# A change to a kernel

A Trainium2 kernel in raw Bass. Each change is traced through the code before it is run; then its result is given, and at the end why.

## The inputs

The reference program's inputs, by name, type and shape:

~~~text
x: float32 [4, 1024, 256]
ctx_1024: float32 [4, 77, 256]
mask_Bx1xSxS2_ff0: float32 [4, 1, 1024, 77]
L0_xattn_ln1_g: float32 [256]
L0_xattn_ln1_b: float32 [256]
L0_xattn_ln2_g: float32 [256]
L0_xattn_ln2_b: float32 [256]
L0_xattn_ln3_g: float32 [256]
L0_xattn_ln3_b: float32 [256]
L0_xattn_a1_wq: float32 [256, 256]
L0_xattn_a1_wk: float32 [256, 256]
L0_xattn_a1_wv: float32 [256, 256]
L0_xattn_a1_wo: float32 [256, 256]
L0_xattn_a1_bo: float32 [256]
L0_xattn_a2_wq: float32 [256, 256]
L0_xattn_a2_wk: float32 [256, 256]
L0_xattn_a2_wv: float32 [256, 256]
L0_xattn_a2_wo: float32 [256, 256]
L0_xattn_a2_bo: float32 [256]
L0_xattn_ff_w1: float32 [256, 2048]
L0_xattn_ff_b1: float32 [2048]
L0_xattn_ff_w2: float32 [1024, 256]
L0_xattn_ff_b2: float32 [256]
L0_xattn_d_q1: float32 [1]
L0_xattn_d_k1: float32 [1]
L0_xattn_d_v1: float32 [1]
L0_xattn_d_w1: float32 [1]
L0_xattn_d_q2: float32 [1]
L0_xattn_d_k2: float32 [1]
L0_xattn_d_v2: float32 [1]
L0_xattn_d_w2: float32 [1]
L1_xattn_ln1_w: float32 [256]
L1_xattn_ln2_w: float32 [256]
L1_xattn_Wq: float32 [256, 1024]
L1_xattn_Wk: float32 [256, 256]
L1_xattn_Wv: float32 [256, 256]
L1_xattn_Wo: float32 [1024, 256]
L1_xattn_Wgate: float32 [256, 1024]
L1_xattn_Wup: float32 [256, 1024]
L1_xattn_Wdown: float32 [1024, 256]
~~~

## The kernel

This version passes the check below. Parts that the changes do not touch are left out, as marked.

~~~python
from contextlib import ExitStack
import concourse.bass as bass
from concourse import mybir
F32 = mybir.dt.float32
BF16 = mybir.dt.bfloat16
I8 = mybir.dt.int8
I16 = mybir.dt.int16
U8 = mybir.dt.uint8
ALU = mybir.AluOpType
ACT = mybir.ActivationFunctionType
AX = mybir.AxisListType
B, S, D, M = 4, 1024, 256, 77
T = B * S
H = 16
DH = 16
HD, KV = 64, 4
P = 128
DC = D // P
CH = 512
NT = CH // P
U = T // CH
FF = 1024
FC = FF // P
HP = 80
HALF = 8 * HP
KT = S // P
HU = 8
ROWT = HU * KT
COLH = 2 * ROWT
# ... lines 30 to 32 left out
BM = B * M
EXP_LN_SET = 6
LN_EPS, RMS_EPS = 1e-5, 1e-6
PRE_ITEMS = [("tr", "A", 0.9, 0)] * 2 + [("q", "A", 1.8, 0)] * 2 + [("k", "A", 1.8, 0)] * 2 + [("v", "A", 1.8, 0)] * 2
TURNED = lambda name, gap=4: [(name, "A", 0.9, gap)] * 2
# ... lines 38 to 48 stand in the diff
    lo, hi = 0.1, 4.0
    for _ in range(30):
        rate = (lo + hi) / 2
        t, at, all_items = float(start), ([], []), []
        for stage, first, last in groups:
            for i in range(first, last):
                _, _, cost, gap = (PRE_ITEMS, POST_ITEMS)[stage][i]
                t += gap if i == first else 0
                if len(all_items) >= 2:
                    t = max(t, all_items[-2][2])
                at[stage].append((t, t + cost * rate, t + cost * rate + 0.5))
                all_items.append(at[stage][-1])
                t += cost * rate
# ... lines 62 to 72 stand in the diff
            out.append((0, *pre[beside[n]]))
# ... lines 74 to 80 stand in the diff
    return sum(x[1] == engine for x in items[:i + 1])
class Beside:
    def __init__(self, *parts):
        self.parts = [[float("-inf"), part] for part in parts]
    def until(self, half):
# ... lines 86 to 94 left out
class Count:
    def __init__(self, sem, per, taken):
        self.sem, self.per, self.taken = sem, per, taken
    def wait(self, eng, u, k):
        eng.wait_ge(self.sem, u * self.per + (self.per + k))
        if eng.engine in (mybir.EngineType.Pool, mybir.EngineType.SP):
            self.plain(eng)
    def plain(self, eng):
        eng.sem_inc(self.taken, 1)
def xattn_pair(nc, a, out):
    ctx = ExitStack()
    with ctx:
        def sb(name, shape, dt):
            return ctx.enter_context(nc.sbuf_tensor(name, shape, dt))
# ... lines 109 to 114 left out
        def count(name, per):
            counts.append(Count(sem(name), per, taken))
            return counts[-1]
        def dram(name, shape, dt):
            return nc.dram_tensor(name, shape, dt, kind="Internal").ap()
        q_dram = dram("q_dram", (B, H, 32, S), BF16)
        k_dram = dram("k_dram", (B, H, 32, S), BF16)
        v_dram = dram("v_dram", (T, D), BF16)
# ... lines 123 to 129 left out
        wq, wk, wv, wo = (weight("a1_w" + x, D, D) for x in "qkvo")
        wq2, wo2 = weight("a2_wq", D, D), weight("a2_wo", D, D)
# ... lines 132 to 139 left out
        raw = sb("raw", [P, 8], F32)
        inv = sb("inv", [P, 8], F32)
        der = sb("der", [P, 8], F32)
        DQ1, DK1, DV1, DW1, DQ2, DK2, DV2, DW2 = range(8)
        AL1, NIA1, LNW1, SHIFT1, OSC1, AL2, OSC2 = range(7)
        eps_half = sb("eps_half", [P, NT], F32)
        QM = sb("QM", [P, 4, S], BF16)
        KC = sb("KC", [P, 2, S], BF16)
        VB = sb("VB", [P, KT, P], BF16)
# ... lines 149 to 158 left out
        xa = sb("xa", [P, NT, D], F32)
# ... lines 160 to 164 left out
        qkv = sb("qkv", [P, 6, CH], BF16)
        x = sb("x", [P, NT, D], F32)
        xn = sb("xn", [P, NT, D], F32)
# ... lines 168 to 174 left out
        q2T = sb("q2T", [P, 2, CH], BF16)
        mask = sb("mask", [P, NT, M], F32)
        rope = sb("rope", [P, 2, CH], F32)
        K2 = sb("K2", [P, 4, QW], BF16)
# ... lines 179 to 188 stand in the diff
        pT = sb("pT", [P, 5, CH], F32)
        pTb = pT[:].bitcast(BF16).rearrange("p c (a n) -> p (c a) n", a=2)
        hid = sb("hid", [P, FC, CH], F32)
        qc, qs = hid[:, 0:4, :], hid[:, 4:8, :]
        rowps = [pb(f"rowps{i}", [P, S], F32) for i in range(2)]
# ... lines 194 to 200 left out
        wk2, wv2 = sc[:].rearrange("p a h k -> p (a h k)")[:, 0:2 * D].rearrange("p (c n) -> p c n", c=2), VW[:, 0:2, :]
        Wk, Wv = VW[:, 2:4, :], VW[:, 4:6, :]
        Wo64 = hid[0:HD, :, :].rearrange("p c (a n) -> p (c a) n", a=2)
# ... lines 204 to 207 left out
        v1T = pp[0:HD, :, 0:BM]
        k28, v28 = q28[:, :, 0:BM], q8[:].rearrange("p a n -> p (a n)")[0:M, :].rearrange("p (b n) -> p b n", b=B)
        k2b = q2T[:, :, 0:BM]
        v2b = qkv[0:M, 0:2, :].rearrange("p a (b n) -> p (a b) n", b=2)
        vws = rope[0:M, :, :].rearrange("p a (h n) -> p a h n", h=2)
        ones = qkv[:, 3:6, :].rearrange("p a n -> p (a n)")
# ... lines 214 to 227 left out
        a_bn = count("a_bn", 1)
        a_stats = count("a_stats", 1)
        a_rstd = count("a_rstd", 3)
        a_normed = count("a_normed", 1)
        a_filled = count("a_filled", len(PRE_ITEMS))
        a_emptied = count("a_emptied", len(PRE_ITEMS))
        a_bf16 = count("a_bf16", 6)
        qkv_out = count("qkv_out", 96)
        k_in = [count(f"k{i}_in", 16) for i in range(2)]
        q_in = [count(f"q{i}_in", 32) for i in range(4)]
        v_in = count("v_in", 16)
        row_filled = count("row_filled", ROWT)
        row_max = count("row_max", ROWT)
        row_bias = count("row_bias", ROWT)
        row_exp = count("row_exp", ROWT)
        log_sum = count("log_sum", HU)
        shift_step = count("shift_step", 4 * HU)
        shift_split = count("shift_split", HU)
        shift_turned = count("shift_turned", HU)
        shift_copied = count("shift_copied", HU)
        shift_in = count("shift_in", 16 * HU)
        col_filled = count("col_filled", COLH)
        col_exp = count("col_exp", COLH)
        probs_ready = count("probs_ready", COLH)
        probs_used = count("probs_used", COLH)
        o_ready = count("o_ready", 2 * HU)
# ... lines 254 to 256 left out
        filled = count("filled", len(POST_ITEMS))
        by_act = count("by_act", emptied(POST_ITEMS, "A", 999))
        by_dve = count("by_dve", emptied(POST_ITEMS, "D", 999))
# ... lines 260 to 267 left out
        exp_ready = count("exp_ready", 16)
        recip_ready = count("recip_ready", 16)
        max_ready = count("max_ready", 8)
        rounded = count("rounded", 8)
        pads = count("pads", 2)
        probs2 = count("probs2", 16)
        gate_ready = count("gate_ready", 4)
        y_out = count("y_out", 16)
        block = ctx.enter_context(nc.Block())
# ... lines 277 to 286 stand in the diff
            a_normed.wait(sp, u, 0)
            a_filled.wait(sp, u, -6)
            sp.dma_start(xa[:], a["x"].rearrange("b s n -> (b s) n")[tok(u * CH, CH), :]
                         .rearrange("(t p) n -> p t n", p=P)).then_inc(xa_in.sem, 16)
        def pre_store(sp, u):
            b, half = u // 2, u % 2
            for i, d in ((0, q_dram), (1, q_dram), (2, k_dram), (3, k_dram)):
                yield PRE_AT[2 + i][2] + 6
                m = i % 2
                a_bf16.wait(sp, u, i + 1)
                sp.dma_start(d[bass.ds(b, 1), 8 * m:8 * m + 8, 0:DH, bass.ds(half * CH, CH)]
                             .rearrange("b h r n -> (b h) r n"), qkv[:, i, :]).then_inc(qkv_out.sem, 16)
            for i in range(2):
                yield PRE_AT[6 + i][2] + 6
                a_bf16.wait(sp, u, 5 + i)
                sp.dma_start(v_dram[tok(u * CH + i * 2 * P, 2 * P), :].rearrange("(t p) n -> p t n", p=P),
# ... lines 303 to 322 stand in the diff
            def output(i):
                h, qh, q = i // 2, i % 2, 32 * (i % 4)
                o_ready.wait(sp, u, i + 1)
                sp.dma_start(o_dram[bass.ds(octet * P + DH * h, DH), bass.ds(b * S + qh * CH, CH)],
                             OS[q:q + DH, i // 4 % 2, :]).then_inc(o_out[i % 8].sem, 16)
            for n in range(ROWT + LAG):
                beside.until(2 * n)
                if n % KT == 1 and KT < n <= ROWT + 1:
                    h = n // KT - 1
                    j, q = h % 4, 32 * ((2 * h + 1) % 4)
                    shift_copied.wait(sp, u, h + 1)
# ... lines 334 to 344 stand in the diff
                o.wait(sp, 2 * b + 1, o.per)
            by_dve.wait(sp, u, 0)
            biased.wait(sp, u, 0)
            sp.dma_start(x[:], a["x"].rearrange("b s n -> (b s) n")[tok(u * CH, CH), :]
                         .rearrange("(t p) n -> p t n", p=P)).then_inc(x_in.sem, 16)
            sp.dma_start(oT[:], o_dram[:, tok(u * CH, CH)].rearrange("(c p) n -> p c n", p=P)).then_inc(x_in.sem, 16)
            sp.dma_start(K2[:].rearrange("p a n -> p (a n)"), k2_dram[bass.ds(b, 1)].rearrange("b p n -> (b p) n")
                         ).then_inc(tables_in.sem, 16)
            sp.dma_start(V2[:], v2_dram[bass.ds(b, 1)].rearrange("b (c p) n -> p (b c) n", p=P)
                         ).then_inc(tables_in.sem, 16)
            sp.dma_start(mask[:], a["mask_Bx1xSxS2_ff0"].rearrange("b o s k -> (b o s) k")[tok(u * CH, CH), :]
                         .rearrange("(t p) k -> p t k", p=P)).then_inc(tables_in.sem, 16)
            for i, t in enumerate(("rcos", "rsin")):
                sp.dma_start(rope[:, i, :], a[t][:, bass.ds(half * CH, CH)]).then_inc(tables_in.sem, 16)
            sp.dma_start(K1[:].rearrange("p a g n -> p (a g n)"), k1_dram[bass.ds(b, 1)].rearrange("b p n -> (b p) n")
                         ).then_inc(tables_in.sem, 16)
            sp.dma_start(VW[:], vw_dram[bass.ds(b, 1)].rearrange("b (c p) n -> p (b c) n", p=P)
                         ).then_inc(tables_in.sem, 16)
        def post_store(sp, u):
            by_dve.wait(sp, u, by_dve.per)
            sp.dma_start(out.rearrange("b s n -> (b s) n")[tok(u * CH, CH), :]
                         .rearrange("(t p) n -> p t n", p=P), xn[:]).then_inc(y_out.sem, 16)
        @block.sync
        def _(sp):
            for c in counts:
                sp.sem_inc(c.sem, c.per)
# ... lines 371 to 393 left out
            for d, first in ((q_dram, 16), (k_dram, 19)):
                for r in range(first, 32, 4):
                    m = min(4, 32 - r)
                    sp.dma_start(d[:, :, r:r + m, :].rearrange("b h r n -> (b h) r n"),
                                 z16[0:64, 0:m * S]).then_inc(scratch_zero, 16)
# ... lines 399 to 401 left out
            for b in range(B):
# ... lines 403 to 405 left out
                sp.dma_start(vw_dram[b].rearrange("(h k) n -> h k n", k=HP)[:, M:HP, :],
                             z32[0:H, 0:3 * D]).then_inc(scratch_zero, 16)
# ... lines 408 to 423 left out
            for g in range(KV):
                for pos in range(2):
                    for cs, src in ((0, krot), (1, kpr)):
                        c0 = (cs * KV + g) * 2 * M + pos * M
                        sp.dma_start(k1_dram[:, HD * pos:HD * pos + HD, c0:c0 + M].rearrange("b r k -> r b k"),
                                     src[HD * (g % 2):HD * (g % 2) + HD, g // 2, :].rearrange("r (b k) -> r b k", b=B)
                                     ).then_inc(setup_placed, 16)
                        n += 1
            for i in range(B * H // 2):
                sp.wait_ge(setup_ready, 4 + i)
                sp.dma_start(vw_dram[i // 8].rearrange("(h k) n -> k h n", k=HP)[0:M, 2 * (i % 8):2 * (i % 8) + 2, :],
# ... lines 435 to 438 left out
            def step(u, pre, attn, post):
                if attn:
                    attn_load(sp, u)
                if pre:
                    pre_load(sp, u + 2)
                if post:
                    post_load(sp, u - 2)
                beside = Beside(*[pre_store(sp, u + 2)] * pre)
                if attn:
                    attn_sync(sp, u, beside)
# ... lines 449 to 458 stand in the diff
            nc.gpsimd.tensor_tensor(rsa[:], rsa[:], eps_half[:], ALU.pow).then_inc(a_rstd.sem, 2)
            yield 0.6
            qkv_out.wait(pool, u, 0)
            for i in range(6):
                yield PRE_AT[2 + i][2] + 0.2
                a_emptied.wait(pool, u, 3 + i)
                nc.gpsimd.tensor_copy(qkv[:, i, :], q8[:, i % 2, :]).then_inc(a_bf16.sem, 1)
        def post_pool(pool, u):
            step = [0]
            at = lambda name, n=0: POST_AT[item(POST_ITEMS, name, n)][2]
            def norm_scale(layer, rms):
                stats.wait(pool, u, layer + 1)
                if rms:
                    nc.gpsimd.tensor_tensor(vap[:], mvp[:, :, 0], mvp[:, :, 0], ALU.mult).then_inc(rstd.sem, 1)
                    step[0] += 1
                    rstd.wait(pool, u, step[0])
                    nc.gpsimd.tensor_tensor(vap[:], vap[:], mvp[:, :, 1], ALU.add).then_inc(rstd.sem, 1)
                    step[0] += 1
                    rstd.wait(pool, u, step[0])
                    nc.gpsimd.tensor_scalar(vap[:], vap[:], RMS_EPS, 1.0, ALU.add, ALU.mult).then_inc(rstd.sem, 1)
                else:
                    nc.gpsimd.tensor_scalar(vap[:], mvp[:, :, 1], LN_EPS, 1.0, ALU.add, ALU.mult).then_inc(rstd.sem, 1)
                step[0] += 1
                rstd.wait(pool, u, step[0])
                nc.gpsimd.tensor_tensor(rsp[:], vap[:], eps_half[:], ALU.pow).then_inc(rstd.sem, 1)
                step[0] += 1
                assert step[0] == RSTD_AT[layer]
# ... lines 486 to 495 left out
            for i in range(2):
                yield at("q2", i)
                by_act.wait(pool, u, emptied(POST_ITEMS, "A", item(POST_ITEMS, "q2", i)))
                nc.gpsimd.tensor_copy(q2T[:, i, :], q28[:, i, :]).then_inc(q2_ready.sem, 1)
            by_dve.wait(pool, u, 0)
            filled.wait(pool, u, 1)
            nc.gpsimd.memset(ppb.rearrange("p t (h k) -> p (t h) k", k=HP)[:, :, M:HP], 0.0).then_inc(pads.sem, 1)
            for n in range(8):
                t, half = n // 2, n % 2
                yield at("sc2", 2 * n + 1) + 1.3
                rounded.wait(pool, u, n + 1)
                if n == 0:
                    pads.wait(pool, u, 1)
                nc.gpsimd.tensor_copy(
                    ppb[:, t, HALF * half:HALF * half + HALF].rearrange("p (h k) -> p h k", k=HP)[:, :, 0:M], p8[:, n % 2]
                ).then_inc(probs2.sem, 1)
            yield at("wo2", 1)
# ... lines 513 to 515 left out
            yield at("ffo", 1)
            norm_scale(2, True)
            filled.wait(pool, u, item(POST_ITEMS, "o2", 0) + 1)
            nc.gpsimd.memset(pp[:].rearrange("p t (h k) -> p (t h) k", k=HP)[:, :, M:HP], 0.0).then_inc(pads.sem, 1)
            pads.wait(pool, u, 2)
# ... lines 521 to 533 stand in the diff
        def l1_probs(pool, u, n):
            hf, t = n // 4, n % 4
# ... lines 536 to 543 stand in the diff
            nc.gpsimd.memset(eps_half[:], -0.5).then_inc(setup_pool, 1)
            nc.gpsimd.memset(q8[:], 0).then_inc(setup_pool, 1)
            pool.wait_ge(setup_dve, 2)
            nc.gpsimd.tensor_scalar(vap[0:M, :], mvp[0:M, :, 1], RMS_EPS, 1.0, ALU.add, ALU.mult).then_inc(setup_pool, 1)
            pool.wait_ge(setup_pool, 3)
            nc.gpsimd.tensor_tensor(rsp[0:M, :], vap[0:M, :], eps_half[0:M, :], ALU.pow).then_inc(setup_pool, 1)
            pool.wait_ge(consts_ready, 1)
            def step(u, pre, attn, post):
                Beside(*[pre_pool(pool, u + 2)] * pre, *[post_pool(pool, u - 2)] * post).rest()
            all_steps(pool, step)
# ... lines 554 to 556 left out
        def pre_act(act, u):
            for i, (name, *_) in enumerate(PRE_ITEMS):
                yield PRE_AT[i][2]
                a_filled.wait(act, u, i + 1)
                if name == "tr":
                    nc.scalar.activation(haT[:, i, :], work[i % 2][:], ACT.Identity, bias=cols[:, 1, i:i + 1],
                                         scale=cols[:, 0, i:i + 1]).then_inc(a_emptied.sem, 1)
                    continue
                step = {"q": DQ1, "k": DK1, "v": DV1}[name]
                a_bf16.wait(act, u, i - 3)
                nc.scalar.activation(q8[:, i % 2, :], work[i % 2][:], ACT.Copy,
                                     scale=inv[:, step:step + 1]).then_inc(a_emptied.sem, 1)
        def attn_act(act, u, beside):
            def column(c):
                col_filled.wait(act, u, c + 1)
                probs_ready.wait(act, u, c - 1)
                nc.scalar.activation(Pi[:, c % 2, :], colps[:], ACT.Exp,
                                     scale=der[:, AL1:AL1 + 1]).then_inc(col_exp.sem, 1)
            for n in range(ROWT + LAG):
                c = 2 * (n - LAG)
                if n < ROWT:
                    row_bias.wait(act, u, n + 1)
                    nc.scalar.activation(rowps[n % 2][:], rowps[n % 2][:], ACT.Exp, bias=ebias[:, n:n + 1],
                                         scale=der[:, AL1:AL1 + 1], accum_out=rowsum[:, n:n + 1]).then_inc(row_exp.sem, 1)
                if c >= 0:
                    column(c)
                if n < ROWT and n % KT == KT - 1:
# ... lines 584 to 586 left out
                    nc.scalar.activation(lnsum[:], rowsum[:, n - KT + 1:n + 1], ACT.Ln).then_inc(log_sum.sem, 1)
                beside.until(2 * n)
                if c >= 0:
                    column(c + 1)
                beside.until(2 * n + 1)
        def post_act(act, u):
            k = lambda name, n=0: item(POST_ITEMS, name, n)
            at = lambda name, n=0: POST_AT[k(name, n)][2]
            def norm_out(layer, gain, bias):
                for c in range(DC):
                    i = k(f"tr{layer}", c)
                    yield POST_AT[i][2]
                    filled.wait(act, u, i + 1)
                    if bias is None:
                        nc.scalar.activation(hT[:, c, :], work[i % 2][:], ACT.Copy,
                                             scale=cols[:, gain, c:c + 1]).then_inc(by_act.sem, 1)
                    else:
                        nc.scalar.activation(hT[:, c, :], work[i % 2][:], ACT.Identity, bias=cols[:, bias, c:c + 1],
# ... lines 605 to 611 stand in the diff
                yield POST_AT[i][2]
                filled.wait(act, u, i + 1)
                nc.scalar.activation(q28[:, m, :], work[i % 2][:], ACT.Copy,
                                     scale=inv[:, DQ2:DQ2 + 1]).then_inc(by_act.sem, 1)
            for n in range(8):
                yield at("sc2", 2 * n + 1) + 1
                softmax_exp(n, der[:, AL2:AL2 + 1])
            for c in range(0, 10, 2):
                i = k("pt2", c)
                yield POST_AT[i][2]
                filled.wait(act, u, i + 1)
                nc.scalar.copy(pTb[:, c, :], work[i % 2][:, 0:CH // 2].bitcast(BF16)).then_inc(by_act.sem, 1)
            for m in range(2):
                i = k("o2", m)
                yield POST_AT[i][2]
                filled.wait(act, u, i + 1)
                nc.scalar.activation(oT[:, m, :], work[i % 2][:], ACT.Copy,
                                     scale=der[:, OSC2:OSC2 + 1]).then_inc(by_act.sem, 1)
            yield from norm_out(1, 4, 5)
            for g in range(8):
# ... lines 632 to 634 left out
                nc.scalar.activation(hid[:, g, :], work[i % 2][:], ACT.Identity,
                                     bias=b1c[:, FC + g:FC + g + 1]).then_inc(by_act.sem, 1)
            for g in (0, 4):
                by_act.wait(act, u, emptied(POST_ITEMS, "A", k("g", g + 3)))
# ... lines 639 to 641 left out
            for hf in range(2):
# ... lines 643 to 645 left out
                for c in range(0, 5, 2):
# ... lines 647 to 649 left out
                    nc.scalar.copy(pT[:, c, :], work[i % 2][:]).then_inc(by_act.sem, 1)
            yield from norm_out(3, 7, None)
            for g in range(8):
                i = k("gate", g)
                yield POST_AT[i][2]
                filled.wait(act, u, i + 1)
                nc.scalar.activation(hid[:, g, :], work[i % 2][:], ACT.Copy).then_inc(by_act.sem, 1)
            for g in (0, 4):
                by_act.wait(act, u, emptied(POST_ITEMS, "A", k("gate", g + 3)))
# ... lines 659 to 661 left out
        def _(act):
            act.wait_ge(weights_in, 16 * NLOADS)
            nc.scalar.activation(der[:, LNW1:LNW1 + 1], raw[:, DW1:DW1 + 1], ACT.Ln).then_inc(setup_act, 1)
            nc.scalar.activation(identb[:], ident[:], ACT.Copy).then_inc(setup_act, 1)
            act.wait_ge(consts_ready, 1)
            exp_ln_table(act)
            def step(u, pre, attn, post):
                beside = Beside(*[pre_act(act, u + 2)] * pre, *[post_act(act, u - 2)] * post)
                if attn:
                    attn_act(act, u, beside)
# ... lines 672 to 678 stand in the diff
            ins.then_inc(a_bn.sem, 1)
            a_bn.wait(dve, u, 1)
            a_bn.plain(dve)
# ... lines 682 to 688 stand in the diff
                ins = nc.vector.tensor_scalar(xa[:, t, :], xa[:, t, :], mva[:, t, 0:1], rsa[:, t:t + 1],
                                              ALU.subtract, ALU.mult)
            ins.then_inc(a_normed.sem, 1)
        def attn_dve(dve, u, beside):
            def column(c):
                col_exp.wait(dve, u, c + 1)
                probs_used.wait(dve, u, c - 3)
                nc.vector.tensor_scalar(Pb[:, c % 4, :], Pi[:, c % 2, :], 255.0, None, ALU.min
                                        ).then_inc(probs_ready.sem, 1)
            def output(i):
                q = 32 * (i % 4)
                probs_used.wait(dve, u, KT * (i + 1))
                o_out[i % 8].wait(dve, u, 16 * (i // 8))
                nc.vector.tensor_scalar(OS[q:q + DH, i // 4 % 2, :], outps[q:q + DH, :],
                                        der[q:q + DH, OSC1:OSC1 + 1], None, ALU.mult
                                        ).then_inc(o_ready.sem, 1)
            def biggest(n):
                row_filled.wait(dve, u, n + 1)
                nc.vector.tensor_reduce(negmax[:, n:n + 1], rowps[n % 2][:], AX.X, ALU.max, negate=True
# ... lines 708 to 756 left out
        def post_dve(dve, u):
# ... lines 758 to 760 left out
            def link(ins):
                links[0] += 1
                ins.then_inc(dve_link.sem, 1)
                dve_link.wait(dve, u, links[0])
# ... lines 765 to 768 left out
            def residual(name, dst, beside=None):
                for i in range(2):
                    yield at(name, i)
                    ps = bank(name, i)[:].rearrange("p (t n) -> p t n", t=2)
                    nc.vector.tensor_tensor(dst[:, 2 * i:2 * i + 2, :], ps, x[:, 2 * i:2 * i + 2, :], ALU.add
                                            ).then_inc(by_dve.sem, 1)
                    if i == 0 and beside:
                        beside()
                by_dve.wait(dve, u, emptied(POST_ITEMS, "D", k(name, 1)))
            def norm(layer, rms, after):
                for t in range(NT):
                    ins = nc.vector.bn_stats(stp[:, t, :], x[:, t, :])
                link(ins)
# ... lines 782 to 788 left out
                for t in range(NT):
                    if rms:
                        ins = nc.vector.tensor_scalar(xn[:, t, :], x[:, t, :], rsp[:, t:t + 1], None, ALU.mult)
                    else:
                        ins = nc.vector.tensor_scalar(xn[:, t, :], x[:, t, :], mvp[:, t, 0:1], rsp[:, t:t + 1],
                                                      ALU.subtract, ALU.mult)
# ... lines 795 to 832 stand in the diff
            biased.wait(dve, u, 2)
            yield from residual("wo2", x)
            yield from norm(1, False, at("wo2", 1))
            for i in range(8):
                yield at("a", i)
                gate_ready.wait(dve, u, 1 + i // 4)
                nc.vector.scalar_tensor_tensor(out=hid[:, i, :], in0=bank("a", i)[:], scalar=b1c[:, i:i + 1],
                                               in1=hid[:, i, :], op0=ALU.add, op1=ALU.mult).then_inc(by_dve.sem, 1)
            biased.wait(dve, u, 3)
            yield from residual("ffo", x)
            yield from norm(2, True, at("ffo", 1))
            def turn_queries(hf, beside=None):
                for m in range(4):
                    yield at(f"wq{hf}", m)
                    ps = bank(f"wq{hf}", m)
                    nc.vector.tensor_tensor(qc[:, m, :], ps[:], rope[:, 0, :], ALU.mult)
                    nc.vector.tensor_tensor(qs[:, m, :], ps[:], rope[:, 1, :], ALU.mult).then_inc(by_dve.sem, 1)
                    if m == 1 and beside:
                        beside()
# ... lines 852 to 882 stand in the diff
            for i in range(8):
                yield at("up", i)
                gate_ready.wait(dve, u, 3 + i // 4)
                nc.vector.tensor_tensor(hid[:, i, :], bank("up", i)[:], hid[:, i, :], ALU.mult).then_inc(by_dve.sem, 1)
            yield from residual("down", xn)
            assert links[0] == POST_LINKS, links[0]
        @block.vector
        def _(dve):
            links = [0]
            def link(ins):
                links[0] += 1
                ins.then_inc(setup_link, 1)
                dve.wait_ge(setup_link, links[0])
            nc.vector.memset(QM[:].rearrange("p h n -> p (h n)").bitcast(F32), 0.0).then_inc(zeroed, 1)
            nc.vector.memset(ones, 1.0).then_inc(zeroed, 1)
            dve.wait_ge(weights_in, 16 * NLOADS)
            for b in range(B):
                link(nc.vector.bn_stats(stp[0:M, b, :], ctxs[:, b, :]))
                link(nc.vector.bn_aggr(mvp[0:M, b, :], stp[0:M, b, :]))
            link(nc.vector.tensor_tensor(vap[0:M, :], mvp[0:M, :, 0], mvp[0:M, :, 0], ALU.mult))
            nc.vector.tensor_tensor(mvp[0:M, :, 1], vap[0:M, :], mvp[0:M, :, 1], ALU.add).then_inc(setup_dve, 2)
# ... lines 904 to 966 left out
            def step(u, pre, attn, post):
                beside = Beside(*[pre_dve(dve, u + 2)] * pre, *[post_dve(dve, u - 2)] * post)
                if attn:
                    attn_dve(dve, u, beside)
                beside.rest()
            all_steps(dve, step)
# ... lines 973 to 981 left out
        def project_rows(ps, src, w, i, chunks, at, filled_sem, w0=0):
            for e in range(2):
                t = 2 * i + e
                for c in range(chunks):
                    if c % 4 == 0 and (e or c):
                        yield at[0] + (at[1] - at[0]) * (e + c / chunks) / 2
                    ins = nc.tensor.matmul(ps[:, e * D:(e + 1) * D], src[:, c, t * P:(t + 1) * P], w[:, w0 + c, :],
                                           start=(c == 0), stop=(c == chunks - 1))
            ins.then_inc(filled_sem, 1)
# ... lines 991 to 1006 stand in the diff
                elif name == "v":
                    yield from project_rows(ps, haT, wv, m, DC, PRE_AT[i], a_filled.sem)
                else:
                    project_T(ps, wq if name == "q" else wk, m, haT, a_filled.sem)
        def attn_pe(pe, u, beside):
            def column(c):
# ... lines 1013 to 1017 left out
                nc.tensor.matmul(colps[:], KC[:, h // 4, kt * P:(kt + 1) * P], QM[:, j, qh * CH:(qh + 1) * CH],
                                 start=True, stop=True).then_inc(col_filled.sem, 1)
            def values(c):
                h, kt, quarter = c // 16, c % KT, 32 * (c // KT % 4)
                if c == 0:
                    v_in.wait(pe, u, 16)
                if kt == 0:
                    o_ready.wait(pe, u, c // KT - 3)
                probs_ready.wait(pe, u, c + 1)
                nc.tensor.matmul(outps[quarter:quarter + DH, :], VB[:, kt, h * DH:(h + 1) * DH], Pb[:, c % 4, :],
                                 start=(kt == 0), stop=(kt == KT - 1)).then_inc(probs_used.sem, 1)
            def row(n):
                h, t = n // KT, n % KT
                if n % (ROWT // 2) == 0:
                    k_in[h // 4].wait(pe, u, 16)
                if t == 0:
                    q_in[h % 4].wait(pe, u, 16 * (h // 4 + 1))
# ... lines 1035 to 1041 left out
            for n in range(ROWT + LAG):
# ... lines 1043 to 1049 left out
                beside.until(2 * n)
                if c > 0:
                    values(c - 1)
                if n % KT == 1 and n > KT and n // KT - 1 < HU:
                    h = n // KT - 1
# ... lines 1055 to 1057 left out
                    nc.tensor.matmul(outps[q:q + 3 * KT, 0:P], shift3[:].rearrange("p r t -> p (r t)"),
                                     identb[:], start=True, stop=True).then_inc(shift_turned.sem, 1)
                if 0 <= c + 2 < COLH:
                    column(c + 2)
                beside.until(2 * n + 1)
            values(COLH - 2)
            values(COLH - 1)
        def post_pe(pe, u, beside_pre):
            for i, (name, *_) in enumerate(POST_ITEMS):
# ... lines 1067 to 1074 stand in the diff
                sm.wait(pe, u, emptied(POST_ITEMS, POST_ITEMS[old][1], old) - (sm.per if i < 2 else 0))
                k = lambda name, n=0: item(POST_ITEMS, name, n)
                act_done = lambda name, n: by_act.wait(pe, u, emptied(POST_ITEMS, "A", k(name, n)))
                dve_done = lambda name, n: by_dve.wait(pe, u, emptied(POST_ITEMS, "D", k(name, n)))
                m = i - k(name)
                if name == "wo":
                    if m == 0:
                        x_in.wait(pe, u, 32)
                    yield from project_rows(ps, oT, wo, m, DC, at, filled.sem)
                elif name in ("tr0", "tr1", "tr2", "tr3"):
# ... lines 1085 to 1087 left out
                elif name == "q2":
                    act_done("tr0", 1)
                    project_T(ps, wq2, m, hT, filled.sem)
                elif name == "sc2":
# ... lines 1092 to 1097 left out
                elif name == "pt2":
                    if m == 0:
                        probs2.wait(pe, u, 8)
# ... lines 1101 to 1111 left out
                elif name == "wo2":
                    act_done("o2", 1)
                    yield from project_rows(ps, oT, wo2, m, DC, at, filled.sem)
# ... lines 1115 to 1119 left out
                elif name == "ffo":
                    dve_done("a", 7)
                    yield from project_rows(ps, hid, w2, m, FC, at, filled.sem)
# ... lines 1123 to 1137 left out
                elif name in ("pt0", "pt1"):
                    hf = int(name[2])
                    if m == 0:
                        probs2.wait(pe, u, 8 + 4 * hf + 4)
# ... lines 1142 to 1144 left out
                elif name in ("pv0", "pv1"):
# ... lines 1146 to 1148 left out
                    yield from project_rows(ps, pT, VW, m, 5, at, filled.sem, 5 * hf)
# ... lines 1150 to 1154 left out
                elif name == "down":
                    dve_done("up", 7)
                    yield from project_rows(ps, hid, Wdown, m, FC, at, filled.sem)
        @block.tensor
        def _(pe):
# ... lines 1160 to 1216 left out
            def step(u, pre, attn, post):
                beside = Beside(*[pre_pe(pe, u + 2, post)] * pre, *[post_pe(pe, u - 2, pre)] * post)
# ... lines 1219 to 1251 left out
~~~

## The check

Each version is built for the chip and then run in the instruction-level simulator with its race detector on. The run must end, and the outputs must be finite and agree with the reference within bounds. A version can fail by a data race, a semaphore race, a deadlock, NaN or inf, wrong values, a read of memory that it has not written, or a refusal by the build. The simulator fills memory that was never written with NaN and refuses most reads of bytes that still belong to an earlier tile.

## Change 1, to the kernel above

~~~diff
--- before.py
+++ after.py
@@ -38,11 +38,11 @@
 def rotary_turn(hf):
     return [(f"pt{hf}", "AD"[i % 2], 0.9, 3) for i in range(5)]
 POST_ITEMS = (
-    [("wo", "D", 1.8, 1)] * 2 + TURNED("tr0", 2) + [("q2", "A", 1.8, 1)] * 2 + [("sc2", "D", 0.8, 1)] * 16
+    [("wo", "D", 1.8, 3)] * 2 + TURNED("tr0") + [("q2", "A", 1.8, 1)] * 2 + [("sc2", "D", 1.6, 1)] * 16
     + [("pt2", "A", 0.4, 2), ("pt2", "D", 0.4, 2)] * 5 + [("o2", "A", 1.2, 1)] * 2 + [("wo2", "D", 1.8, 1)] * 2
-    + TURNED("tr1", 2) + [("g", "A", 1.8, 1)] * 8 + [("a", "D", 1.8, 1)] * 8 + [("ffo", "D", 7, 1)] * 2 + TURNED("tr2")
-    + [("wq0", "D", 1.8, 1)] * 4 + [("sc0", "D", 1.2, 1)] * 8 + [("wq1", "D", 1.8, 0)] * 4 + rotary_turn(0)
-    + [("sc1", "D", 1.2, 1)] * 8 + [("pv0", "D", 4.4, 0)] * 2 + rotary_turn(1) + [("pv1", "D", 4.4, 1)] * 2
+    + TURNED("tr1") + [("g", "A", 1.8, 1)] * 8 + [("a", "D", 1.8, 1)] * 8 + [("ffo", "D", 7, 1)] * 2 + TURNED("tr2")
+    + [("wq0", "D", 1.8, 1)] * 4 + [("sc0", "D", 1.8, 1)] * 8 + [("wq1", "D", 1.8, 0)] * 4 + rotary_turn(0)
+    + [("sc1", "D", 1.8, 1)] * 8 + [("pv0", "D", 4.4, 0)] * 2 + rotary_turn(1) + [("pv1", "D", 4.4, 1)] * 2
     + TURNED("tr3") + [("gate", "A", 1.8, 1)] * 8 + [("up", "D", 1.8, 1)] * 8 + [("down", "D", 7, 1)] * 2)
 assert len(PRE_ITEMS) % 2 == 0 and len(POST_ITEMS) % 2 == 0
 def places(groups, start, end):
@@ -62,11 +62,11 @@
         lo, hi = (rate, hi) if t < end else (lo, rate)
     return at
 def groups():
-    beside = {"wo": "tr", "q2": "q", "sc2": "k", "wo2": "v"}
+    beside = {"sc2": "q", "g": "k", "gate": "v"}
     runs = lambda items: [(n, min(i for i, x in enumerate(items) if x[0] == n),
                            max(i for i, x in enumerate(items) if x[0] == n) + 1) for n in dict.fromkeys(x[0] for x in items)]
     pre = {n: (first, last) for n, first, last in runs(PRE_ITEMS)}
-    out = []
+    out = [(0, *pre["tr"])]
     for n, first, last in runs(POST_ITEMS):
         out.append((1, first, last))
         if n in beside:
@@ -74,7 +74,7 @@
     return out
 HALVES = 2 * (ROWT + LAG)
 GROUPS = groups()
-PRE_AT, POST_AT = places(GROUPS, 0, HALVES - 2)
+PRE_AT, POST_AT = places(GROUPS, 3, HALVES - 2)
 def item(items, name, n=0):
     return [i for i, x in enumerate(items) if x[0] == name][n]
 def emptied(items, engine, i):
@@ -179,10 +179,10 @@
         V2 = sb("V2", [P, 10, P], BF16)
         K1 = sb("K1", [P, 2, KV, 2 * M], F32)
         VW = sb("VW", [P, 10, D], F32)
-        sc = sb("sc", [P, 2, 8, M], F32)
-        nmx = sb("nmx", [P, 2, 8], F32)
-        lsum = sb("lsum", [P, 2, 8], F32)
-        rsum = sb("rsum", [P, 2, 8], F32)
+        sc = sb("sc", [P, 4, 8, M], F32)
+        nmx = sb("nmx", [P, 4, 8], F32)
+        lsum = sb("lsum", [P, 4, 8], F32)
+        rsum = sb("rsum", [P, 4, 8], F32)
         p8 = sb("p8", [P, 2, 8, M], U8)
         pp = sb("pp", [P, NT, HALF], F32)
         ppb = pp[:].bitcast(BF16)
@@ -277,10 +277,12 @@
         tok = lambda t0, n: bass.ds(t0, n)
         NLOADS = 12 + 4 + 8 + 3 + 8 + 7
         RSTD_AT = [2, 4, 8, 12]
-        def all_steps(eng, step):
+        def all_steps(eng, step, before_attention=lambda: None):
             for first, last, *stages in ((-2, 0, True, False, False), (0, 2, True, True, False),
                                          (2, U - 2, True, True, True), (U - 2, U, False, True, True),
                                          (U, U + 2, False, False, True)):
+                if first == 0:
+                    before_attention()
                 with eng.Fori(0, last - first) as i:
                     step(i + first, *stages)
         def pre_load(sp, u):
@@ -303,20 +305,16 @@
                              qkv[:, 4 + i, :].rearrange("p (t n) -> p t n", t=2)).then_inc(qkv_out.sem, 16)
         def heads(d, u, h, n):
             return d[bass.ds(u // 2, 1), bass.ds((u % 2) * HU + h, n)].rearrange("b h r n -> (b h r) n")
-        def queries(sp, u, h):
+        def queries(sp, u, h, following):
             j = h % 4
-            probs_used.wait(sp, u, 16 * (h - 3))
-            sp.dma_start(QM[32 * j:32 * j + 32, j, :], heads(q_dram, u, h, 1)).then_inc(q_in[j].sem, 16)
+            probs_used.wait(sp, u, 16 * (h - 3) + following * COLH)
+            sp.dma_start(QM[32 * j:32 * j + 32, j, :], heads(q_dram, (u + following) % U, h, 1)).then_inc(q_in[j].sem, 16)
+        def keys(sp, u, quad):
+            sp.dma_start(KC[:, quad, :], heads(k_dram, u, 4 * quad, 4)).then_inc(k_in[quad].sem, 16)
         def attn_load(sp, u):
-            b, octet = u // 2, u % 2
-            qkv_out.wait(sp, 2 * b + 1, qkv_out.per)
-            for quad in range(2):
-                probs_used.wait(sp, u, -COLH // 2 * (1 - quad))
-                sp.dma_start(KC[:, quad, :], heads(k_dram, u, 4 * quad, 4)).then_inc(k_in[quad].sem, 16)
-                if quad == 0:
-                    for h in range(4):
-                        queries(sp, u, h)
-            sp.dma_start(VB[:], v_dram[tok(b * S, S), bass.ds(octet * P, P)]
+            probs_used.wait(sp, u, 0)
+            keys(sp, u, 1)
+            sp.dma_start(VB[:], v_dram[tok((u // 2) * S, S), bass.ds((u % 2) * P, P)]
                          .rearrange("(t p) n -> p t n", p=P)).then_inc(v_in.sem, 16)
         def attn_sync(sp, u, beside):
             b, octet = u // 2, u % 2
@@ -334,11 +332,16 @@
                     sp.dma_start(QM[32 * j + 16:32 * j + 19, j, :],
                                  shiftT[q:q + 3 * KT, :]).then_inc(shift_in.sem, 16)
                 c = n - LAG
-                if c > 0 and c % KT == 1 and c // KT - 1 in range(4):
-                    queries(sp, u, c // KT + 3)
+                if c == ROWT // 2 + 1:
+                    probs_used.wait(sp, u, COLH // 2)
+                    qkv_out.wait(sp, (u + 1) % U // 2 * 2 + 1, qkv_out.per)
+                    keys(sp, (u + 1) % U, 0)
+                if c > KT and c % KT == 1:
+                    queries(sp, u, (c // KT + 3) % HU, c // KT > 4)
                 if c > 4 and c % 4 == 1:
                     output(c // 4 - 1)
             output(2 * HU - 1)
+            queries(sp, u, 3, True)
         def post_load(sp, u):
             b, half = u // 2, u % 2
             for o in o_out:
@@ -449,10 +452,18 @@
                 beside.rest()
                 if post:
                     post_store(sp, u - 2)
-            all_steps(sp, step)
+            def before_attention():
+                qkv_out.wait(sp, 1, qkv_out.per)
+                keys(sp, 0, 0)
+                for h in range(4):
+                    queries(sp, 0, h, False)
+            all_steps(sp, step, before_attention)
             y_out.wait(sp, U - 1, 16)
+            k_in[0].wait(sp, U, 16)
+            for q in q_in:
+                q.wait(sp, U, 16)
         def pre_pool(pool, u):
-            yield 0.5
+            yield 1.5
             a_stats.wait(pool, u, 1)
             nc.gpsimd.tensor_scalar(rsa[:], mva[:, :, 1], LN_EPS, 1.0, ALU.add, ALU.mult).then_inc(a_rstd.sem, 1)
             a_rstd.wait(pool, u, 1)
@@ -521,13 +532,15 @@
             for n in range(8):
                 yield at(f"sc{n // 4}", 2 * (n % 4) + 1)
                 if n == 4:
+                    l1_probs(pool, u, 2)
                     l1_probs(pool, u, 3)
                 max_ready.wait(pool, u, n + 1)
-                nc.gpsimd.tensor_tensor(sc[:, n % 2], sc[:, n % 2], nmx[:, n % 2, :].unsqueeze(2).broadcast_to([P, 8, M]),
+                nc.gpsimd.tensor_tensor(sc[:, n % 4], sc[:, n % 4], nmx[:, n % 4, :].unsqueeze(2).broadcast_to([P, 8, M]),
                                         ALU.add).then_inc(diff_ready.sem, 1)
-                if n % 4:
-                    l1_probs(pool, u, n - 1)
+                if n % 4 >= 2:
+                    l1_probs(pool, u, n - 2)
             yield at("sc1", 7) + 2
+            l1_probs(pool, u, 6)
             l1_probs(pool, u, 7)
             yield at("pv1", 1)
             norm_scale(3, True)
@@ -536,8 +549,8 @@
             recip_ready.wait(pool, u, 8 + n + 1)
             if hf == 1 and t == 0:
                 filled.wait(pool, u, item(POST_ITEMS, "pt0", 4) + 1)
-            nc.gpsimd.tensor_tensor(pp[:, t, :].rearrange("p (h k) -> p h k", k=HP)[:, :, 0:M], sc[:, n % 2],
-                                    rsum[:, n % 2, :].unsqueeze(2).broadcast_to([P, 8, M]),
+            nc.gpsimd.tensor_tensor(pp[:, t, :].rearrange("p (h k) -> p h k", k=HP)[:, :, 0:M], sc[:, n % 4],
+                                    rsum[:, n % 4, :].unsqueeze(2).broadcast_to([P, 8, M]),
                                     ALU.mult).then_inc(probs2.sem, 1)
         @block.gpsimd
         def _(pool):
@@ -605,7 +618,7 @@
                                              scale=cols[:, gain, c:c + 1]).then_inc(by_act.sem, 1)
             def softmax_exp(n, scale):
                 diff_ready.wait(act, u, n + 1)
-                nc.scalar.activation(sc[:, n % 2], sc[:, n % 2], ACT.Exp, scale=scale).then_inc(exp_ready.sem, 1)
+                nc.scalar.activation(sc[:, n % 4], sc[:, n % 4], ACT.Exp, scale=scale).then_inc(exp_ready.sem, 1)
             yield from norm_out(0, 2, 3)
             for m in range(2):
                 i = k("q2", m)
@@ -672,7 +685,7 @@
                 beside.rest()
             all_steps(act, step)
         def pre_dve(dve, u):
-            yield 0
+            yield 1
             xa_in.wait(dve, u, 16)
             for t in range(NT):
                 ins = nc.vector.bn_stats(sta[:, t, :], xa[:, t, :])
@@ -682,7 +695,7 @@
             for t in range(NT):
                 ins = nc.vector.bn_aggr(mva[:, t, :], sta[:, t, :])
             ins.then_inc(a_stats.sem, 1)
-            yield 1
+            yield 2
             a_rstd.wait(dve, u, 3)
             a_stats.wait(dve, u, 1)
             for t in range(NT):
@@ -795,38 +808,38 @@
                 ins.then_inc(normed.sem, 1)
             def softmax_sum(n, quant):
                 exp_ready.wait(dve, u, n + 1)
-                link(nc.vector.tensor_reduce(lsum[:, n % 2, :], sc[:, n % 2], AX.X, ALU.add))
+                link(nc.vector.tensor_reduce(lsum[:, n % 4, :], sc[:, n % 4], AX.X, ALU.add))
                 if quant:
-                    link(nc.vector.tensor_scalar(lsum[:, n % 2, :], lsum[:, n % 2, :], raw[:, DW2:DW2 + 1], None, ALU.mult))
-                nc.vector.reciprocal(rsum[:, n % 2, :], lsum[:, n % 2, :]).then_inc(recip_ready.sem, 1)
+                    link(nc.vector.tensor_scalar(lsum[:, n % 4, :], lsum[:, n % 4, :], raw[:, DW2:DW2 + 1], None, ALU.mult))
+                nc.vector.reciprocal(rsum[:, n % 4, :], lsum[:, n % 4, :]).then_inc(recip_ready.sem, 1)
                 if quant:
                     recip_ready.wait(dve, u, n + 1)
                     probs2.wait(dve, u, n - 1 if n > 1 else -8)
-                    nc.vector.tensor_tensor(p8[:, n % 2], sc[:, n % 2], rsum[:, n % 2, :].unsqueeze(2).broadcast_to([P, 8, M]),
+                    nc.vector.tensor_tensor(p8[:, n % 2], sc[:, n % 4], rsum[:, n % 4, :].unsqueeze(2).broadcast_to([P, 8, M]),
                                             ALU.mult).then_inc(rounded.sem, 1)
             yield at("wo")
             biased.wait(dve, u, 1)
             yield from residual("wo", x)
             y_out.wait(dve, u, 0)
             yield from norm(0, False, at("wo", 1))
-            for n in range(9):
+            for n in range(10):
                 if n < 8:
-                    if n >= 2:
-                        rounded.wait(dve, u, n - 1)
+                    if n >= 4:
+                        rounded.wait(dve, u, n - 3)
                     for q in range(2):
                         yield at("sc2", 2 * n + q)
                         ps = bank("sc2", 2 * n + q)[:, 0:QW].rearrange("p (h k) -> p h k", h=4)
-                        link(nc.vector.tensor_reduce(nmx[:, n % 2, 4 * q:4 * q + 4], ps, AX.X, ALU.max, negate=True))
+                        link(nc.vector.tensor_reduce(nmx[:, n % 4, 4 * q:4 * q + 4], ps, AX.X, ALU.max, negate=True))
                         ins = nc.vector.tensor_tensor(
-                            sc[:, n % 2, 4 * q:4 * q + 4, :], ps,
-                            nmx[:, n % 2, 4 * q:4 * q + 4].unsqueeze(2).broadcast_to([P, 4, M]), ALU.add)
+                            sc[:, n % 4, 4 * q:4 * q + 4, :], ps,
+                            nmx[:, n % 4, 4 * q:4 * q + 4].unsqueeze(2).broadcast_to([P, 4, M]), ALU.add)
                         ins.then_inc(by_dve.sem, 1)
                     by_dve.wait(dve, u, emptied(POST_ITEMS, "D", k("sc2", 2 * n + 1)))
                     dve.sem_inc(diff_ready.sem, 1)
                 else:
-                    yield at("sc2", 15) + 2
-                if n:
-                    softmax_sum(n - 1, True)
+                    yield at("sc2", 15) + n - 7
+                if n >= 2:
+                    softmax_sum(n - 2, True)
             for c in range(1, 10, 2):
                 yield at("pt2", c)
                 nc.vector.tensor_copy(pTb[:, c, :], bank("pt2", c)[:, 0:CH // 2].bitcast(BF16)).then_inc(by_dve.sem, 1)
@@ -852,31 +865,31 @@
             def scores(hf):
                 for t in range(4):
                     n = 4 * hf + t
-                    if n >= 2:
+                    if n >= 4:
                         yield at(f"sc{hf}", 2 * t)
-                        probs2.wait(dve, u, 8 + n - 1)
+                        probs2.wait(dve, u, 8 + n - 3)
                     for q in range(2):
                         yield at(f"sc{hf}", 2 * t + q)
                         ps = bank(f"sc{hf}", 2 * t + q)[:, 0:QW].rearrange("p (h k) -> p h k", h=4)
                         nc.vector.scalar_tensor_tensor(
-                            out=sc[:, n % 2, 4 * q:4 * q + 4, :], in0=ps, scalar=HD ** -0.5,
+                            out=sc[:, n % 4, 4 * q:4 * q + 4, :], in0=ps, scalar=HD ** -0.5,
                             in1=mask[:, t:t + 1, :].broadcast_to([P, 4, M]), op0=ALU.mult, op1=ALU.add
                         ).then_inc(by_dve.sem, 1)
                     by_dve.wait(dve, u, emptied(POST_ITEMS, "D", k(f"sc{hf}", 2 * t + 1)))
-                    nc.vector.tensor_reduce(nmx[:, n % 2, :], sc[:, n % 2], AX.X, ALU.max, negate=True
+                    nc.vector.tensor_reduce(nmx[:, n % 4, :], sc[:, n % 4], AX.X, ALU.max, negate=True
                                             ).then_inc(max_ready.sem, 1)
-                    if t:
-                        softmax_sum(8 + n - 1, False)
+                    if t >= 2:
+                        softmax_sum(8 + n - 2, False)
             def turned(hf):
                 for c in range(1, 5, 2):
                     yield at(f"pt{hf}", c)
                     nc.vector.tensor_copy(pT[:, c, :], bank(f"pt{hf}", c)[:]).then_inc(by_dve.sem, 1)
             yield from turn_queries(0)
             yield from scores(0)
-            yield from turn_queries(1, lambda: softmax_sum(11, False))
+            yield from turn_queries(1, lambda: (softmax_sum(10, False), softmax_sum(11, False)))
             yield from turned(0)
             yield from scores(1)
-            yield from residual("pv0", x, lambda: softmax_sum(15, False))
+            yield from residual("pv0", x, lambda: (softmax_sum(14, False), softmax_sum(15, False)))
             yield from turned(1)
             yield from residual("pv1", x)
             yield from norm(3, True, at("pv1", 1))
@@ -991,16 +1004,23 @@
         def pre_pe(pe, u, beside_post):
             for i, (name, *_) in enumerate(PRE_ITEMS):
                 yield PRE_AT[i][0]
-                if beside_post and i % 2 == 0:
-                    before = max(g[2] for k, g in enumerate(GROUPS) if g[0] and GROUPS[k + 1:k + 2] == [(0, i, i + 2)])
-                    by_act.wait(pe, u - 4, emptied(POST_ITEMS, "A", before - 1))
-                    by_dve.wait(pe, u - 4, emptied(POST_ITEMS, "D", before - 1))
+                if beside_post and i < 2:
+                    old = len(POST_ITEMS) - 2 + i
+                    (by_act if POST_ITEMS[old][1] == "A" else by_dve).wait(
+                        pe, u - 4, emptied(POST_ITEMS, POST_ITEMS[old][1], old) - (by_act if POST_ITEMS[old][1] == "A" else by_dve).per)
+                elif beside_post:
+                    first = i - i % 2
+                    before = max(g[2] for k, g in enumerate(GROUPS) if g[0] and GROUPS[k + 1:k + 2] == [(0, first, first + 2)])
+                    before += i % 2 - 2
+                    (by_act if POST_ITEMS[before][1] == "A" else by_dve).wait(
+                        pe, u - 4, emptied(POST_ITEMS, POST_ITEMS[before][1], before))
                 ps = work[i % 2]
-                a_emptied.wait(pe, u, i - 1)
+                if i == 2:
+                    a_emptied.wait(pe, u, 2)
+                else:
+                    a_emptied.wait(pe, u, i - 1)
                 if i == 0:
                     a_normed.wait(pe, u, 1)
-                if i == 2:
-                    a_emptied.wait(pe, u, 2)
                 m = i % 2
                 if name == "tr":
                     turn_tiles(ps, xa, m).then_inc(a_filled.sem, 1)
@@ -1067,8 +1087,8 @@
                 at = POST_AT[i]
                 yield at[0]
                 for g, (stage, first, last) in enumerate(GROUPS):
-                    if beside_pre and stage == 0 and GROUPS[g + 1][1] == i:
-                        a_emptied.wait(pe, u + 4, last)
+                    if beside_pre and stage == 0 and i - GROUPS[g + 1][1] in (0, 1):
+                        a_emptied.wait(pe, u + 4, last - 1 + i - GROUPS[g + 1][1])
                 ps = work[i % 2]
                 old = (i - 2) % len(POST_ITEMS)
                 sm = by_act if POST_ITEMS[old][1] == "A" else by_dve
~~~

### Trace

1. The hunks in order.
 - POST_ITEMS: new costs and gaps. No memory touched.
 - `groups()`: `tr` now comes first of all; `q` follows `sc2`, `k` follows `g`, `v` follows `gate`. `places` starts at 3.
 - `sc`, `nmx`, `lsum`, `rsum`: two slots become four.
 - `all_steps`: a `before_attention` hook.
 - `queries`, `keys`, `attn_load`, `attn_sync`: loads of `QM` and `KC[:, 0]` for unit u+1 move into unit u; semaphores `probs_used`, `q_in`, `k_in`, `qkv_out`.
 - SP tail: waits for the extra loads.
 - `pre_pool`, `pre_dve`: later yield times.
 - Layer softmax on Pool, ACT and DVE: `n % 2` becomes `n % 4`, lag one becomes lag two.
 - `pre_pe`, `post_pe`: waits on the `work` banks per item rather than per group.

2. Counter arithmetic. `Count.wait(eng, u, k)` waits for `u * per + (per + k)`, and SP starts each counter at `per`. So the wait needs `u*per + k` real increments. Constants: KT = 8, HU = 8, ROWT = 64, COLH = 128, U = 8.

3. Query slots. Does a load overwrite a live slot? Slot j is h%4. In `attn_sync` the condition `c > KT and c % KT == 1` holds at c = 9, 17, 25, 33, 41, 49, 57, giving h = 4, 5, 6, 7, 0, 1, 2, the last three with `following` true, and `queries(sp, u, 3, True)` closes the unit. The wait `16 * (h - 3) + following * COLH` is 16 for h = 4 (head 0 finished) and 80 for the following h = 0 (head 4 finished, the previous user of slot 0). The last, h = 3, waits for 128. The slots are safe by these waits.

4. Query counts. `q_in` has 32 per unit. Before attention each slot gets 16; unit 0 adds 16 for h+4 and 16 for the following unit, making 48. PE in unit 1 asks `16 * (h // 4 + 1)` plus 32, which is 48 for h < 4. The counts agree. After unit 7 the slot holds 8*32+16, while the tail `q.wait(sp, U, 16)` needs 256+16. This agrees too.

5. Key buffers. `keys(sp, u, 1)` follows `probs_used.wait(sp, u, 0)`, so all earlier columns are done. `KC[:, 0]` for the next unit follows `probs_used.wait(sp, u, COLH // 2)`, so columns 0 to 63, heads 0 to 3, are done. The row matmuls of those heads were issued earlier on the PE queue, and the Trainium skill on TensorE states that matmuls start and complete in program order. No overwrite is found there.

6. The new DRAM-side wait: `qkv_out.wait(sp, (u + 1) % U // 2 * 2 + 1, qkv_out.per)`. Which producer does it need? `qkv_out` has 96 per unit: four q/k stores and two v stores of 16.
 - u = 0: (1 // 2)*2 + 1 = 1, so 192 increments. `before_attention` already waited for exactly those. It closes.
 - u = 1: (2 // 2)*2 + 1 = 3, so 3*96 + 96 = 384, every store of pre units 0, 1, 2 and 3.
 Pre units 0 and 1 run in the first loop, pre unit 2 runs beside attention 0, and pre unit 3 runs beside attention 1, through `pre_store(sp, u + 2)`. The wait in attention 1 therefore needs stores issued by SP in the same step. Are all six issued before the wait?

7. Place of the wait. It sits at `c == ROWT // 2 + 1`, so c = 33 and n = 33 + LAG, after `beside.until(2 * n)` with 2n = 66 + 2·LAG. The value of LAG and the body of `until` are left out; `until(half)` is taken to run the parts whose yielded time is up to that half. The loop has 64 + LAG trips and HALVES = 128 + 2·LAG.

8. Place of the v stores. They yield `PRE_AT[6 + i][2] + 6` for i = 0, 1. The `v` group follows `gate`; only `up` and `down` come after it.
 Costs after v: 8*1.8 + 2*7 = 28.4, plus gaps 1 + 1. `places` fits the end to HALVES - 2 = 126 + 2·LAG. Hence v ends near 124 + 2·LAG - 28.4·rate, and the last store stands at about 130.5 + 2·LAG - 28.4·rate.
 For it to come by 66 + 2·LAG, rate must exceed about 2.27. All costs sum to about 205 for post and 12.6 for pre, with gaps of 40. The rate is then at most about (126 + 2·LAG - 3 - 40)/218. With LAG of a few row tiles it is about 0.4 to 0.5; it would reach 2.27 only with LAG above 200, more than three times the 64 row tiles of a unit. LAG cancels from the comparison otherwise.
 So at c = 33 the two v stores of pre unit 3 are not yet issued. This holds although post is false in unit 1, because PRE_AT is one fixed table.

9. Does anyone else issue them? `qkv_out.sem` is incremented only by the `pre_store` DMAs on SP in the printed lines. At the wait SP has seen at most 3*96 + 64 = 352 increments, below 384. SP stands on the wait, so `beside` never resumes; the v stores stay behind it in the same stream. Queries 7 of the unit also come after the wait. The cycle is SP on itself, so no scheduling by other engines can break it. The old `attn_load` wait for unit 2 came in step 2, after step 1's `beside.rest()`, so it did not meet this.

10. Softmax slots, briefly. In the quantised layer the `sc[:, n % 4]` writer at n = 4 waits `rounded.wait(dve, u, 1)`, slot 0's last reader. `p8[:, n % 2]` keeps its wait for `probs2`. In the second layer n = 4 waits for probs2 8 + 1, and Pool issues `l1_probs` 0 at n = 2, 1 at n = 3, 2 and 3 at n = 4, then 4, 5 at n = 6, 7 and 6, 7 afterwards. Each index occurs once. It closes.

11. PE bank waits, briefly. For i = 2 the old second wait `a_emptied` 2 is kept; i = 3 waits for 2. In `post_pe` the two items after a pre group wait for `last - 1` and `last`, the matching bank users. These paths with post begin only at u = 2, beyond the stall.

12. Space. `sc` grows by 4928 bytes per partition and the three small tensors by 64 each, 5120 in all. The total cannot be formed, since many allocations are left out; a refusal remains a small possibility.

13. Weighing. The slots, query counts and softmax order hold. The certain fault is the wait at c = 33 of unit 1, needing 384 where 352 can be present, with the missing v stores later on the same engine. Units before it show nothing that fails. The forecast is a deadlock, with a build refusal for space far behind.

Verdict before the run: it deadlocks (chance of passing: 4 in 100).

### Result

The version deadlocked.

~~~text
DeadlockException: Deadlock detected!
simulate(): machine quiescent with 5 timeline(s) still parked — deadlock:
  Core 0: SP waits for an instruction of its own.
  The program has branches, so an instruction said to be still to come may never run.
  Core 0: SP is stuck at I-599 (EventSemaphore, just before kernel.py:313): qkv_out (Sem123) is 448 and must be >= 480. SP I-460 (DMACopy, kernel.py:299) adds 16 on each pass of its loop, and SP is stuck in that loop at I-599; 11 more instructions would add to it.
  Core 0: PE is stuck at I-14264 (EventSemaphore, just before kernel.py:1038): shift_in (Sem140) is 336 and must be >= 352. SP I-429 (DMACopy, kernel.py:332) adds 16 on each pass of its loop, and SP is stuck in that loop at I-599; 23 more instructions would add to it.
  Core 0: PL is stuck at I-1960 (EventSemaphore, just before kernel.py:476): a_emptied (Sem121) is 38 and must be >= 39. ACT I-2827 (Activation, kernel.py:575) adds 1 on each pass of its loop, and ACT is stuck in that loop at I-3503; 15 more instructions would add to it.
  Core 0: DVE is stuck at I-7769 (EventSemaphore, just before kernel.py:709): col_exp (Sem142) is 336 and must be >= 337. ACT I-2887 (Activation, kernel.py:586) adds 1 on each pass of its loop, and ACT is stuck in that loop at I-3503; 383 more instructions would add to it.
  Core 0: ACT is stuck at I-3503 (EventSemaphore, just before kernel.py:586): col_filled (Sem141) is 336 and must be >= 337. PE I-13502 (Matmult, kernel.py:1038) adds 1 on each pass of its loop, and PE is stuck in that loop at I-14264; 383 more instructions would add to it.
~~~

## Trying a fix

Steps 6 to 9 found it: SP at I-599 sees `qkv_out` at 448 of 480, including the initial 96; the missing 32 are unit 3's v stores. The key wait must count only the four q/k stores, and `attn_load` must regain the full wait before loading `VB`.

~~~diff
--- before.py
+++ after.py
@@ -315,4 +315,5 @@
             probs_used.wait(sp, u, 0)
             keys(sp, u, 1)
+            qkv_out.wait(sp, u // 2 * 2 + 1, qkv_out.per)
             sp.dma_start(VB[:], v_dram[tok((u // 2) * S, S), bass.ds((u % 2) * P, P)]
                          .rearrange("(t p) n -> p t n", p=P)).then_inc(v_in.sem, 16)
@@ -335,5 +336,5 @@
                 if c == ROWT // 2 + 1:
                     probs_used.wait(sp, u, COLH // 2)
-                    qkv_out.wait(sp, (u + 1) % U // 2 * 2 + 1, qkv_out.per)
+                    qkv_out.wait(sp, (u + 1) % U // 2 * 2 + 1, 64)
                     keys(sp, (u + 1) % U, 0)
                 if c > KT and c % KT == 1:
~~~

The observed 448 is exactly the new threshold in unit 1. In every odd unit but the last the v stores follow this wait on SP, so no uncounted increment can stand in for a q or k store. The restored wait at the next unit's start follows `beside.rest()` and protects `VB`. The main risk is a second fault from unit 2 on, where the new `work` bank waits and four softmax slots first run; their printed counts close. Chance of passing: 87 in 100.

The patched version passed the check.

The run confirms that counting only 64 increments of the last unit the early key load needs (unit u + 2 in an odd unit u before the last), with the full wait back in `attn_load`, ends the deadlock; it was not run on a chip and did not test the two hunks apart. The fault is cured and the prefetch kept. What it gives up is independence from the order on SP: the partial count holds because the v stores stand behind that wait. A separate counter for the v stores would remove that reliance.

## Why change 1 failed

The rule comes from the code and the message: an instruction stream cannot pass a wait that needs increments issued only behind that wait in the same stream. Before the change, the full wait stood in `attn_load` of the next attention pair, after the previous step's `beside.rest()` had issued every store it counted, so the place of the v stores within that step did not matter. A chip would hang too: SP's program has the same order there.

The trace in hindsight. The forecast was right, and steps 6 to 9 decided it. Step 8 has one false number: "gaps of 40"; the first-item gaps of `POST_ITEMS` sum to 41, which leaves its conclusion standing.

Steps 7 and 8 rested on the left-out `until` and LAG. The result supports them: `shift_in` at 336 is 208 real, five heads of unit 1, so SP's n lay between 41 and 48 and LAG between 8 and 15, far below 200. Step 12's space doubt is settled, since the version built. The patched version passed with the lines of steps 10 and 11 unchanged, in agreement with what they found.

To carry over. When a load is prefetched into an earlier loop step, recount its wait in that step and check that no increment it needs is issued only behind it on the waiting engine, especially where one semaphore also counts stores the load does not read.
